# A change to a kernel

A Trainium2 kernel in raw Bass. Each change is traced through the code before it is run; then its result is given, and at the end why.

## The inputs

From the reference program:

~~~python
kernel_name = 'mk_prb_d1_jaxref_r8_47442a'
_drawn_inputs = setup_inputs
def setup_inputs(seed: int=0):
    np.random.seed(seed)
    _w = jnp.asarray
    def _L0_attn_setup():
        import jax, jax.numpy as jnp
        import numpy as np
        B, N, D_MODEL, H = (4, 256, 128, 16)
        key = jax.random.key(seed)
        k1, k2, k3 = jax.random.split(key, 3)
        x = jax.random.normal(k1, (B, N, D_MODEL), dtype=jnp.float32)
        Wqkv = jax.random.normal(k2, (3 * D_MODEL, D_MODEL), dtype=jnp.float32) * 0.02
        bqkv = jnp.zeros((3 * D_MODEL,), dtype=jnp.float32)
        Wo = jax.random.normal(k3, (D_MODEL, D_MODEL), dtype=jnp.float32) * 0.02
        bo = jnp.zeros((D_MODEL,), dtype=jnp.float32)
        return {'x': x, 'Wqkv': Wqkv, 'bqkv': bqkv, 'Wo': Wo, 'bo': bo}
    _L0_attn_in = _L0_attn_setup()
    def _L0_ffn_setup():
        import jax, jax.numpy as jnp
        import numpy as np
        B, S, E, H, NE, TOP_K = (4, 256, 128, 256, 8, 2)
        key = jax.random.key(seed)
        ks = jax.random.split(key, 5)
        s = 0.02
        return {'x': jax.random.normal(ks[0], (B, S, E), jnp.float32), 'w1': jax.random.normal(ks[1], (NE, E, H), jnp.float32) * s, 'b1': jnp.zeros((NE, H), jnp.float32), 'w2': jax.random.normal(ks[2], (NE, H, H), jnp.float32) * s, 'b2': jnp.zeros((NE, H), jnp.float32), 'w3': jax.random.normal(ks[3], (NE, H, E), jnp.float32) * s, 'b3': jnp.zeros((NE, E), jnp.float32), 'gate_w': jax.random.normal(ks[4], (E, NE), jnp.float32) * s, 'gate_b': jnp.zeros((NE,), jnp.float32)}
    _L0_ffn_in = _L0_ffn_setup()
    _d = {'L0_attn_x': _L0_attn_in['x'], 'L0_attn_Wqkv': _L0_attn_in['Wqkv'], 'L0_attn_bqkv': _L0_attn_in['bqkv'], 'L0_attn_Wo': _L0_attn_in['Wo'], 'L0_attn_bo': _L0_attn_in['bo'], 'L0_ffn_w1': _L0_ffn_in['w1'], 'L0_ffn_b1': _L0_ffn_in['b1'], 'L0_ffn_w2': _L0_ffn_in['w2'], 'L0_ffn_b2': _L0_ffn_in['b2'], 'L0_ffn_w3': _L0_ffn_in['w3'], 'L0_ffn_b3': _L0_ffn_in['b3'], 'L0_ffn_gate_w': _L0_ffn_in['gate_w'], 'L0_ffn_gate_b': _L0_ffn_in['gate_b']}
    _x0 = _d['L0_attn_x']
    _d['L0_attn_x'] = jax.random.normal(jax.random.fold_in(jax.random.key(seed), 1), (16, 512, 128), dtype=_x0.dtype)
    del _x0
    return _d
def setup_inputs(seed=0):
    import zlib
    import numpy as np
    out = dict(_drawn_inputs(seed))
    spreads = {'L0_attn_bqkv': (0.0, 0.357),
     'L0_attn_bo': (0.0, 0.1),
     'L0_ffn_b1': (0.0, 0.8),
     'L0_ffn_b2': (0.0, 0.8),
     'L0_ffn_b3': (0.0, 0.334),
     'L0_ffn_gate_b': (0.0, 0.474)}
    factors = {'L0_attn_Wqkv': 8.0,
     'L0_ffn_w1': 8.0,
     'L0_ffn_w2': 8.0,
     'L0_ffn_w3': 8.0,
     'L0_ffn_gate_w': 2.89}
    for name, (base, spread) in spreads.items():
        noise = np.random.default_rng([zlib.crc32(name.encode()), seed]).standard_normal(out[name].shape)
        drawn = base * np.exp(spread * noise) if base else spread * noise
        out[name] = jnp.asarray(drawn.astype(out[name].dtype))
    for name, factor in factors.items():
        out[name] = (out[name] * factor).astype(out[name].dtype)
    return out
~~~

## The kernel

This version passes the check below. Parts that the changes do not touch are left out, as marked.

~~~python
import concourse.bass as bass
from concourse import mybir
from contextlib import ExitStack
F32, BF16, I32, U32 = mybir.dt.float32, mybir.dt.bfloat16, mybir.dt.int32, mybir.dt.uint32
ALU, ACT, AX = mybir.AluOpType, mybir.ActivationFunctionType, mybir.AxisListType
P = 128
HEADS, HD = 16, 8
NB, SEQ, D = 16, 512, 128
CH = SEQ // P
TILES = NB * CH
NE, HID = 8, 256
SPLITS = 3
STACK = SPLITS * SPLITS * HD
SROWS = STACK + SPLITS
QUAD = 4
UNITS = HEADS // QUAD * CH
VW = 9 * HEADS + 24
SLOT = 256
ETILES = 72
WCOLS = HID + 2 * HID + 2 * D + D + 4
W2AT, W3AT, B3AT, BIAT = HID, 3 * HID, 3 * HID + 2 * D, 3 * HID + 3 * D
MOE0, MOE1, PER = 4, 10, 12
assert (MOE1 - MOE0) * PER == ETILES and ETILES * SLOT >= 2 * NB * SEQ + NE * (SLOT - 1)
EPS = 1e-5
SCALE = 1.0 / float(HD) ** 0.5
def build_block_kernel(nc, x, wq, wk, wv, wo, bq, bk, bv, bo, gate_w, gate_b, wall, ident, tri, iota, prio, out):
    with ExitStack() as ctx:
        def sb(name, shape, dt=F32):
            return ctx.enter_context(nc.sbuf_tensor(name, shape, dt))
        def sem(name):
            return ctx.enter_context(nc.semaphore(name))
        xn = sb("xn", [P, TILES, D])
        wq_s, wk_s, wv_s, wo_s = (sb(n, [P, P]) for n in ("wq_s", "wk_s", "wv_s", "wo_s"))
        bq_s, bk_s = sb("bq_s", [P, 1]), sb("bk_s", [P, 1])
        bv_s, bo_s = sb("bv_s", [P, D]), sb("bo_s", [P, D])
        gw_s, gb_s = sb("gw_s", [P, NE]), sb("gb_s", [P, NE])
        ident_s, ident_b = sb("ident_s", [P, P]), sb("ident_b", [P, P], BF16)
        prio_s, iota_s = sb("prio_s", [P, NE]), sb("iota_s", [P, ETILES])
        stats, small = sb("stats", [P, TILES, 6]), sb("small", [P, 6, TILES])
        gate1, gate2 = sb("gate1", [P, TILES]), sb("gate2", [P, TILES])
        slots = sb("slots", [P, 2, TILES], U32)
        etile = sb("etile", [P, ETILES], U32)
        xq_rows, xv_rows = sb("xq_rows", [P, CH, D]), sb("xv_rows", [P, CH, D])
        xqT, xvT = sb("xqT", [P, SEQ]), sb("xvT", [P, SEQ])
        qk_f, qk_r = sb("qk_f", [P, 2, SEQ]), sb("qk_r", [P, SEQ])
        parts = sb("parts", [P, 2, SPLITS, SEQ], BF16)
        qstack = [sb(f"qstack{i}", [P, HEADS, SEQ], BF16) for i in range(2)]
        kstack = [sb(f"kstack{i}", [P, HEADS, SEQ], BF16) for i in range(2)]
        v_s = [sb(f"v_s{i}", [P, CH, VW]) for i in range(2)]
        probs = sb("probs", [P, CH, QUAD, SEQ])
        mx, mr = sb("mx", [P, CH, HEADS]), sb("mr", [P, CH, HEADS])
# ... lines 52 to 59 left out
        xT = [sb(f"xT{i}", [P, SLOT]) for i in range(2)]
        h1, h2 = sb("h1", [P, 2, SLOT]), sb("h2", [P, 2, SLOT])
        ring = probs[:, :, :, :].rearrange("p a b c -> p (a b c)")
        def blocks(n, count):
            return ring[:, n * SEQ:(n + count) * SEQ]
        first_f = [qk_f] + [blocks(2 * g, 2).rearrange("p (s t) -> p s t", s=2) for g in range(2)]
        first_parts = [parts] + [blocks(4 + SPLITS * g, SPLITS).bitcast(BF16)
                                 .rearrange("p (s i t) -> p s i t", s=2, i=SPLITS) for g in range(2)]
        gate_xT = [blocks(10 + i, 1) for i in range(2)]
        flat = lambda a: a[:, :, :].rearrange("p c d -> p (c d)")
        wide = [w_e[i][:, k * SEQ:(k + 1) * SEQ] for i in range(3) for k in range(2)] + [flat(h2)]
        zeros = flat(h1)
        pair_b = flat(xs[0]).bitcast(BF16)
        tri_b, ones_b = flat(xs[1])[:, 0:64].bitcast(BF16), flat(xs[1])[:, 64:128].bitcast(BF16)
        tri_f = flat(xs[2])[:, 0:P]
        v3 = lambda a: a.rearrange("p (t e) -> p t e", e=NE)
        tok = lambda a: a[:, :, None].to_broadcast([P, TILES, NE])
        per_e = lambda a: a[:, None, :].to_broadcast([P, TILES, NE])
        col = [flat(ys[k // 4])[:, k % 4 * TILES:(k % 4 + 1) * TILES] for k in range(8)]
        logit, shifted, ex, w_gate = wide[0:4]
        picks, rank = wide[4:6], wide[6]
        counts, end, base = xT[0][:, 0:5 * NE], xT[1][:, 0:NE], xT[1][:, NE:2 * NE]
        gathered = [w_e[i][:, 0:2 * CH * D].rearrange("p (k d) -> p k d", d=D) for i in range(2)]
        outbuf = [w_e[2][:, i * CH * D:(i + 1) * CH * D].rearrange("p (c d) -> p c d", d=D) for i in range(2)]
        psS = ctx.enter_context(nc.psum_tensor("psS", [P, 4, 512], F32))
        psM = ctx.enter_context(nc.psum_tensor("psM", [P, 2, 512], F32))
        psV = ctx.enter_context(nc.psum_tensor("psV", [P, 512], F32))
        psX = ctx.enter_context(nc.psum_tensor("psX", [P, 512], F32))
        first_banks = [psM[:, 0, :], psM[:, 1, :], psX[:, :], psS[:, 3, :]]
        max_banks = first_banks[0:3]
        psMT = psX[:, 0:256].bitcast(BF16)
        stack_d = nc.dram_tensor("stack_rows", [2, 2, HEADS, STACK, SEQ], BF16, kind="Internal").ap()
        max_d = nc.dram_tensor("max_rows", [2, SPLITS * HEADS, SEQ], BF16, kind="Internal").ap()
        xs_d = nc.dram_tensor("slot_rows", [ETILES * SLOT, D], F32, kind="Internal").ap()
        ys_d = nc.dram_tensor("slot_outs", [ETILES * SLOT, D], F32, kind="Internal").ap()
        xs_v = xs_d.rearrange("(n p c) d -> n p (c d)", p=P, c=2)
        ys_v = ys_d.rearrange("(n p c) d -> n p (c d)", p=P, c=2)
        x_v = x.rearrange("b (p c) d -> b p (c d)", c=CH)
        out_v = out.rearrange("b (p c) d -> b p (c d)", c=CH)
        LN_GROUPS = 4
        s_const, s_zero, s_cst, s_zset = sem("s_const"), sem("s_zero"), sem("s_cst"), sem("s_zset")
        s_ones = sem("s_ones")
        ROWS = 16 * 2 * SPLITS
        CLEAR = 8 * P
        CONSTANTS = 16 * 14
        s_x = [sem(f"s_x{i}") for i in range(LN_GROUPS)]
        s_dve, s_pool = sem("s_dve"), sem("s_pool")
        s_var, s_sd = sem("s_var"), sem("s_sd")
        s_xn = sem("s_xn")
        s_gxt, s_gx, s_logit = sem("s_gxt"), sem("s_gx"), sem("s_logit")
        s_lread = sem("s_lread")
        s_gshift, s_gexp, s_gsum = sem("s_gshift"), sem("s_gexp"), sem("s_gsum")
        s_gdve, s_gpool = sem("s_gdve"), sem("s_gpool")
        s_etile = sem("s_etile")
        s_base = sem("s_base")
        s_pick, s_rank, s_ranked, s_slots = sem("s_pick"), sem("s_rank"), sem("s_ranked"), sem("s_slots")
        s_xqrow, s_xqt, s_xq = sem("s_xqrow"), sem("s_xqt"), sem("s_xq")
        s_xvrow, s_xvt, s_xv = sem("s_xvrow"), sem("s_xvt"), sem("s_xv")
        s_qp, s_kp, s_qf, s_kf = sem("s_qp"), sem("s_kp"), sem("s_qf"), sem("s_kf")
        s_part, s_rows = sem("s_part"), sem("s_rows")
        s_stack = [[sem(f"s_stack{i}{q}") for q in range(HEADS // QUAD)] for i in range(2)]
        s_vp, s_v = sem("s_vp"), sem("s_v")
        s_mxmm, s_mx, s_mp = sem("s_mxmm"), sem("s_mx"), sem("s_mp")
# ... lines 123 to 129 left out
        s_xs = [sem(f"s_xs{i}") for i in range(3)]
        s_yst = [sem(f"s_yst{i}") for i in range(3)]
        s_xt, s_xT, s_h1m, s_h1 = sem("s_xt"), sem("s_xT"), sem("s_h1m"), sem("s_h1")
        s_h2m, s_h2, s_ym, s_y = sem("s_h2m"), sem("s_h2"), sem("s_ym"), sem("s_y")
        s_gath = [sem(f"s_gath{i}") for i in range(2)]
        s_out = [sem(f"s_out{i}") for i in range(2)]
        AHEAD = 1
        s_half, s_comb = sem("s_half"), sem("s_comb")
        s_settled = sem("s_settled")
        MAX_UNITS = 15
        AUX = ["max_turn", "xv_turn", "pv_last", "xq_turn", "out0", "out1", "out2", "out3", "q_proj", "v_proj",
               "att_turn", "k_proj", "wo"]
        AUX_MOE = ["max_turn", "pv_last", "xq_turn", "xv_turn", "q_proj", "v_proj", "k_proj",
                   "out0", "out1", "out2", "out3", "att_turn", "wo"]
        def between(b, moe):
            if not moe:
                return [(a, None) for a in AUX if (has_qk(b) or a not in ("xq_turn", "q_proj", "k_proj"))
                        and (has_next(b) or a not in ("max_turn", "xv_turn", "v_proj"))]
            aux = [(a, None) for a in AUX_MOE]
# ... lines 149 to 158 left out
        def turned_out(c, moe):
            return (psV[:, :], psM[:, 1, :], psM[:, 0, :], psX[:, :])[c] if moe else psS[:, c, :]
        def settle(eng):
            eng.sem_inc(s_settled, 1)
        def has_qk(b):
            return not isinstance(b, int) or b + 3 < NB
        def has_next(b):
            return not isinstance(b, int) or b + 1 < NB
        COMBINED = {10: range(0, 3), 11: range(3, 6), 12: range(6, 8), 13: range(8, 10), 14: range(10, 12),
                    15: range(12, 15)}
        def combined(b):
            return COMBINED.get(b, range(0)) if isinstance(b, int) else range(0)
        def batches(eng, body, loop_first=True):
            if loop_first:
                with eng.Fori(0, MOE0 // 2) as i:
# ... lines 174 to 183 left out
        block = ctx.enter_context(nc.Block())
        @block.sync
        def _(sp):
            for dst, src in ((xn[:, 0:2 * CH, :].rearrange("p (b c) d -> p b (c d)", c=CH), x_v[0:2]),
                             (xn[:, 2 * CH:4 * CH, :].rearrange("p (b c) d -> p b (c d)", c=CH), x_v[2:4])):
                sp.dma_start(dst, src.rearrange("b p k -> p b k")).then_inc(s_x[0], 16)
            for dst, src in ((ident_s[:, :], ident), (wq_s[:, :], wq), (wk_s[:, :], wk), (wv_s[:, :], wv),
                             (wo_s[:, :], wo), (bq_s[:, :], bq), (bk_s[:, :], bk),
                             (bv_s[:, :], bv.partition_broadcast(P)), (bo_s[:, :], bo.partition_broadcast(P)),
                             (gw_s[:, :], gate_w), (gb_s[:, :], gate_b.partition_broadcast(P)),
                             (prio_s[:, :], prio.partition_broadcast(P)), (iota_s[:, :], iota.partition_broadcast(P)),
                             (tri_f, tri)):
                sp.dma_start(dst, src).then_inc(s_const, 16)
            for b in range(4, NB, 2):
                sp.dma_start(xn[:, CH * b:CH * (b + 2), :].rearrange("p (b c) d -> p b (c d)", c=CH),
                             x_v[b:b + 2].rearrange("b p k -> p b k")).then_inc(s_x[b // 4], 16)
            def clear(first, last):
                for r in range(first * CLEAR, last * CLEAR, CLEAR):
                    sp.dma_start(xs_d[r:r + CLEAR, :].rearrange("(p r) d -> p (r d)", p=P)
                                 .rearrange("p (i k) -> p i k", i=2),
                                 zeros[:, None, :].to_broadcast([P, 2, SEQ])).then_inc(s_zero, 16)
            def write_rows(g, pair, par, parts=parts):
                sp.wait_ge(s_part, 8 * (g + 1))
                settle(sp)
                if not isinstance(g, int) or g >= 2:
                    for q in range(HEADS // QUAD):
                        sp.wait_ge(s_stack[par][q], 32 * pair)
                for i in range(SPLITS):
                    for side in range(2):
# ... lines 213 to 217 left out
            def read_rows(par, q):
                for side, stack in ((0, qstack), (1, kstack)):
                    sp.dma_start(stack[par][0:STACK, QUAD * q:QUAD * (q + 1), :],
                                 stack_d[side, par, QUAD * q:QUAD * (q + 1)].rearrange("h r t -> r h t")).then_inc(s_stack[par][q], 16)
            def write_max(g, par):
                sp.wait_ge(s_mT, g + 1)
                sp.dma_start(max_d[par], mT[:, :]).then_inc(s_mw, 16)
            def read_max(g, par):
                sp.wait_ge(s_mw, 16 * (g + 1))
                sp.dma_start(qstack[par][STACK:SROWS, :, :],
                             max_d[par].rearrange("(s h) t -> s h t", s=SPLITS)).then_inc(s_mrow, 16)
            def expert_of(n):
                return sp.value_load(etile[0:1, bass.ds(n, 1)], min_val=0, max_val=NE - 1)
            def load_weights(e, t):
                sp.dma_start(w_e[t % 3][:, :], wall[bass.ds(e, 1)].rearrange("e p n -> (e p) n")) \
                    .then_inc(s_w[t % 3], 16)
            def load_rows(n, t):
                sp.dma_start(xs[t % 3][:, :, :].rearrange("p c d -> p (c d)"),
                             xs_v[bass.ds(n, 1)].rearrange("n p k -> (n p) k")).then_inc(s_xs[t % 3], 16)
# ... lines 237 to 299 left out
            def store_out(g):
                sp.wait_ge(s_comb, g + 1)
                sp.dma_start(out_v[g], outbuf[g % 2].rearrange("p c d -> p (c d)")).then_inc(s_out[g % 2], 16)
# ... lines 303 to 307 left out
        def _(pool):
# ... lines 309 to 326 left out
            def link(ins):
                done[0] += 1
                ins.then_inc(s_pool, 1)
                pool.wait_ge(s_pool, done[0])
            def over_experts(dst, src, last=link):
                four = flat(ys[2])[:, 0:4 * TILES].rearrange("p (t e) -> p t e", e=4)
                two = flat(xs[2])[:, P:P + 2 * TILES].rearrange("p (t e) -> p t e", e=2)
                link(pool.tensor_tensor(four, src[:, :, 0:4], src[:, :, 4:8], ALU.add))
                link(pool.tensor_tensor(two, four[:, :, 0:2], four[:, :, 2:4], ALU.add))
                last(pool.tensor_tensor(dst[:, :, None], two[:, :, 0:1], two[:, :, 1:2], ALU.add))
            def route():
                w, tmp = w_gate, wide[1]
                pool.wait_ge(s_gdve, 1)
                pool.tensor_tensor(v3(shifted), v3(logit), tok(col[0]), ALU.subtract).then_inc(s_gshift, 1)
                pool.wait_ge(s_gexp, 1)
                over_experts(col[1], v3(ex), lambda ins: ins.then_inc(s_gsum, 1))
                pool.wait_ge(s_gdve, 2)
                pool.tensor_tensor(v3(w), v3(ex), tok(col[2]), ALU.mult).then_inc(s_gpool, 1)
                for k in range(2):
                    pool.wait_ge(s_gdve, 3 + 2 * k)
                    pool.tensor_tensor(v3(rank), v3(rank), per_e(prio_s[:, :]), ALU.mult).then_inc(s_gpool, 1)
                    pool.wait_ge(s_gdve, 4 + 2 * k)
                    if k == 0:
                        link(pool.tensor_tensor(w, w, picks[0], ALU.subtract))
                        pool.tensor_tensor(w, w, picks[0], ALU.subtract).then_inc(s_gpool, 1)
                pool.tensor_tensor(pair_b, picks[0], picks[1], ALU.add).then_inc(s_pick, 1)
                in_tile, total = wide[0:2]
                pool.wait_ge(s_ranked, 3)
                a, b_, n = wide[2], wide[3], 1
                while n < TILES:
                    link(pool.tensor_scalar(b_[:, 0:n * NE], a[:, 0:n * NE], 1.0, 0.0, ALU.mult, ALU.add))
                    link(pool.tensor_tensor(b_[:, n * NE:], a[:, n * NE:], a[:, :-n * NE], ALU.add))
                    a, b_, n = b_, a, 2 * n
                link(pool.tensor_tensor(rank, a, total, ALU.subtract))
                link(pool.tensor_tensor(rank, rank, in_tile, ALU.add))
                pool.wait_ge(s_base, 1)
                link(pool.tensor_tensor(v3(rank), v3(rank), per_e(base), ALU.add))
                for k in range(2):
                    link(pool.tensor_tensor(tmp, picks[k], rank, ALU.mult))
                    over_experts(col[4 + k], v3(tmp))
                    ins = pool.tensor_scalar(slots[:, k, :], col[4 + k], 1.0, 0.0, ALU.mult, ALU.add)
                    if k == 0:
                        link(ins)
                ins.then_inc(s_slots, 1)
            def scatter(g):
                for t in range(CH * g, CH * (g + 1)):
                    for k in range(2):
                        pool.indirect_dma_start(
                            out=xs_d, out_offset=bass.IndirectOffsetOnAxis(ap=slots[:, k, t:t + 1], axis=0),
                            in_=xn[:, t, :], in_offset=None).then_inc(s_scat, 16)
            def gather(g):
                if g >= 2:
                    pool.wait_ge(s_comb, g - 1)
                for k in range(2):
                    for c in range(CH):
                        t = CH * g + c
                        pool.indirect_dma_start(
                            out=gathered[g % 2][:, CH * k + c, :], out_offset=None, in_=ys_d,
                            in_offset=bass.IndirectOffsetOnAxis(ap=slots[:, k, t:t + 1], axis=0)) \
                            .then_inc(s_gath[g % 2], 16)
# ... lines 387 to 389 left out
            pool.wait_ge(s_ones, 1)
            pool.memset(kstack[0][64:96, :, :], 1.0).then_inc(s_ones, 1)
            pool.wait_ge(s_ones, 2)
            for g in range(3):
                split(g, first_f[g], first_parts[g], True)
                if g == 0:
                    pool.memset(kstack[1][64:96, :, :], 1.0).then_inc(s_ones, 1)
                    pool.wait_ge(s_ones, 3)
                    pool.memset(v_s[1][:, :, :], 1.0).then_inc(s_ones, 1)
                    pool.wait_ge(s_ones, 4)
            def body(b, i, par, moe):
                if isinstance(b, int) and b < MOE0:
                    if b == 0:
                        route()
                        pool.wait_ge(s_slots, 1)
                        pool.wait_ge(s_zero, 16 * ETILES * SLOT // CLEAR)
                        pool.wait_ge(s_xn, LN_GROUPS)
                    else:
                        pool.wait_ge(s_res, AHEAD + b)
                    for g in range(4 * b, 4 * b + 4):
                        scatter(g)
                for g in combined(b):
                    if g == 0:
                        for i in range(3):
                            pool.wait_ge(s_yst[i], 16 * AHEAD + 16 * ETILES // 3)
                    gather(g)
                pool.wait_ge(s_xres, 16 * (b + 1))
                pool.tensor_tensor(xres[:, :, :], xres[:, :, :], bo_s[:, None, :].to_broadcast([P, CH, D]),
                                   ALU.add).then_inc(s_xb, 1)
                if has_qk(b):
                    split(b + 3)
# ... lines 421 to 424 left out
        def _(act):
            def deviation(i):
                act.wait_ge(s_var, i + 1)
                t0, t1 = TILES // LN_GROUPS * i, TILES // LN_GROUPS * (i + 1)
                act.activation(small[:, 3, t0:t1], small[:, 2, t0:t1], ACT.Sqrt).then_inc(s_sd, 1)
            def step(kind, t, b):
                if kind == "pv_last":
                    act.wait_ge(s_pvu, UNITS * (b + 1))
                    act.activation(ot[:, 3, :], psV[:, :], ACT.Copy).then_inc(s_ot, 1)
                elif kind == "xq_turn":
                    act.wait_ge(s_xqt, b + 4)
                    act.activation(xqT[:, :], psX[:, :], ACT.Copy).then_inc(s_xq, 1)
                elif kind == "q_proj":
                    act.wait_ge(s_qp, b + 4)
                    act.wait_ge(s_part, 8 * (b + 3))
                    act.activation(qk_f[:, 0, :], psM[:, 1, :], ACT.Identity, bias=bq_s[:, 0:1]).then_inc(s_qf, 1)
                elif kind == "k_proj":
                    act.wait_ge(s_kp, b + 4)
                    act.activation(qk_f[:, 1, :], psX[:, :], ACT.Identity, bias=bk_s[:, 0:1]).then_inc(s_kf, 1)
                elif kind == "att_turn":
                    act.wait_ge(s_att, b + 1)
                    act.activation(attT[:, :], psV[:, :], ACT.Copy).then_inc(s_attT, 1)
                elif kind in ("up", "mid"):
                    n = PER * (b - MOE0) + t
                    mm, done, bank, dst, at = (s_h1m, s_h1, 0, h1, BIAT) if kind == "up" else \
                        (s_h2m, s_h2, 1, h2, BIAT + 2)
                    act.wait_ge(mm, n + 1)
                    for c in range(2):
                        act.activation(dst[:, c, :], psS[:, bank, c * SLOT:(c + 1) * SLOT], ACT.Gelu,
                                       bias=w_e[t % 3][:, at + c:at + c + 1]).then_inc(done, 1)
            act.wait_ge(s_const, CONSTANTS)
            deviation(0)
            for g in range(3):
                act.wait_ge(s_xqt, g + 1)
                if g == 1:
                    act.wait_ge(s_vp, 1)
                act.activation(xqT[:, :], psS[:, g, :], ACT.Copy).then_inc(s_xq, 1)
                act.wait_ge(s_qp, g + 1)
                act.activation(first_f[g][:, 0, :], psM[:, 1, :], ACT.Identity, bias=bq_s[:, 0:1]).then_inc(s_qf, 1)
                act.wait_ge(s_kp, g + 1)
                act.activation(first_f[g][:, 1, :], psX[:, :], ACT.Identity, bias=bk_s[:, 0:1]).then_inc(s_kf, 1)
            for g in range(NB):
                if g % 4 == 0 and g // 4 + 1 < LN_GROUPS:
                    deviation(g // 4 + 1)
                act.wait_ge(s_gxt, g + 1)
                if g >= 2:
                    act.wait_ge(s_logit, g - 1)
                act.activation(gate_xT[g % 2], psS[:, g % 3, :], ACT.Copy).then_inc(s_gx, 1)
            act.wait_ge(s_gshift, 1)
            act.activation(ex, shifted, ACT.Exp).then_inc(s_gexp, 1)
            act.wait_ge(s_rank, 1)
            for dst, i in ((wide[0], 0), (wide[1], 1), (wide[2], 1)):
                act.activation(dst, psM[:, i, :], ACT.Copy).then_inc(s_ranked, 1)
            act.wait_ge(s_logit, NB)
            act.wait_ge(s_rows, 3 * ROWS)
            def body(b, i, par, moe):
                for u in range(UNITS):
                    for half in range(2):
                        act.wait_ge(s_st, 2 * UNITS * b + 2 * u + half + 1)
                        if u >= CH and half == 0:
                            act.wait_ge(s_pvu, UNITS * b + u - CH + 1)
                        act.activation(probs[:, u % CH, 2 * half:2 * half + 2, :],
                                       psS[:, 2 * half:2 * half + 2, :], ACT.Exp, scale=SCALE).then_inc(s_exp, 1)
                    if u % CH == 0 and u:
                        q = u // CH - 1
                        act.wait_ge(s_pvu, UNITS * b + CH * (q + 1))
                        act.activation(ot[:, q, :], psV[:, :], ACT.Copy).then_inc(s_ot, 1)
                for kind, t in between(b, moe):
                    step(kind, t, b)
            batches(act, body)
        @block.tensor
        def _(pe):
            def turn_rows(dst, rows, done):
                for c in range(CH):
                    mm = pe.transpose(dst[:, c * P:(c + 1) * P], rows[:, c, :], ident_s[:, :])
                mm.then_inc(done, 1)
            def max_tiles(g, pair, par, first, last):
                for i in range(first, last):
                    h, c = i // CH, i % CH
                    if i % (QUAD * CH) == 0:
                        pe.wait_ge(s_stack[par][h // QUAD], 32 * (pair + 1))
                    if i >= 3:
                        pe.wait_ge(s_mx, 4 * HEADS * g + i - 2)
                    pe.matmul(max_banks[i % 3], qstack[par][0:STACK, h, c * P:(c + 1) * P],
                              kstack[par][0:STACK, h, :], start=True, stop=True).then_inc(s_mxmm, 1)
            def pv_unit(b, par, u):
                q, kc = u // CH, u % CH
# ... lines 512 to 523 left out
            def step(kind, t, b, par, moe=False):
# ... lines 525 to 530 left out
                elif kind == "xv_turn":
                    pe.wait_ge(s_xvrow, 16 * (b + 1))
                    pe.wait_ge(s_mx, 4 * HEADS * (b + 2))
                    turn_rows(psM[:, 0, :], xv_rows, s_xvt)
                elif kind == "max_turn":
# ... lines 536 to 540 left out
                elif kind == "q_proj":
                    pe.wait_ge(s_xq, b + 4)
                    pe.matmul(psM[:, 1, :], wq_s[:, :], xqT[:, :], start=True, stop=True).then_inc(s_qp, 1)
                elif kind == "k_proj":
                    pe.matmul(psX[:, :], wk_s[:, :], xqT[:, :], start=True, stop=True).then_inc(s_kp, 1)
                elif kind == "v_proj":
                    pe.wait_ge(s_xv, b + 2)
# ... lines 548 to 601 left out
                        if t:
                            pe.wait_ge(s_y, AHEAD + n)
                        for c in range(2):
                            for k in range(2):
                                at = W3AT + k * D
                                mm = pe.matmul(psS[:, 3, c * P:(c + 1) * P], h2[:, k, c * P:(c + 1) * P],
                                               w[:, at:at + D], start=(k == 0), stop=(k == 1))
                        mm.then_inc(s_ym, 1)
            pe.wait_ge(s_const, CONSTANTS)
            pe.sem_inc(s_xvt, AHEAD)
            pe.wait_ge(s_xn, 1)
            for g in range(3):
                turn_rows(psS[:, g, :], xn[:, CH * g:CH * (g + 1), :], s_xqt)
            for g in range(3):
                pe.wait_ge(s_xq, g + 1)
                if g:
                    pe.wait_ge(s_qf, g)
                pe.matmul(psM[:, 1, :], wq_s[:, :], xqT[:, :], start=True, stop=True).then_inc(s_qp, 1)
                if g:
                    pe.wait_ge(s_kf, g)
                pe.matmul(psX[:, :], wk_s[:, :], xqT[:, :], start=True, stop=True).then_inc(s_kp, 1)
                if g == 0:
                    for c in range(CH):
                        mm = pe.matmul(psM[:, 0, c * P:(c + 1) * P], xqT[:, c * P:(c + 1) * P], wv_s[:, :],
                                       start=True, stop=True)
                    mm.then_inc(s_vp, 1)
            def gate(g):
                if g < NB:
                    if g % 4 == 0:
                        pe.wait_ge(s_xn, g // 4 + 1)
                    if g >= 3:
                        pe.wait_ge(s_gx, g - 2)
                    turn_rows(psS[:, g % 3, :], xn[:, CH * g:CH * (g + 1), :], s_gxt)
                if g:
                    pe.wait_ge(s_gx, g)
                    for c in range(CH):
                        at = NE * (CH * (g - 1) + c)
                        mm = pe.matmul(psV[:, at:at + NE], gate_xT[(g - 1) % 2][:, c * P:(c + 1) * P], gw_s[:, :],
                                       start=True, stop=True)
                    mm.then_inc(s_logit, 1)
            pe.wait_ge(s_v, 1)
            pe.wait_ge(s_qf, 3)
            pe.wait_ge(s_kf, 3)
            before = NB // 2 + 1
            for g in range(before):
                gate(g)
            for h in range(HEADS):
                if before + h <= NB:
                    gate(before + h)
                if h % QUAD == 0:
                    pe.wait_ge(s_stack[0][h // QUAD], 32)
                for c in range(CH):
                    if h:
                        pe.wait_ge(s_mx, CH * (h - 1) + c + 1)
                    pe.matmul(first_banks[c], qstack[0][0:STACK, h, c * P:(c + 1) * P],
                              kstack[0][0:STACK, h, :], start=True, stop=True).then_inc(s_mxmm, 1)
            pe.wait_ge(s_lread, 1)
            pe.wait_ge(s_cst, 1)
            step("max_turn", None, -1, 1)
            pe.wait_ge(s_pick, 1)
            pe.wait_ge(s_mx, 4 * HEADS)
            for i, m in enumerate((tri_b, ones_b)):
                mm = pe.matmul(psM[:, i, :], m, pair_b, start=True, stop=True)
            mm.then_inc(s_rank, 1)
            pe.wait_ge(s_ranked, 3)
            pe.wait_ge(s_mT, 1)
            def body(b, i, par, moe):
                if moe:
                    pe.wait_ge(s_y, AHEAD + PER * (b - MOE0))
                elif isinstance(b, int):
                    pe.wait_ge(s_y, AHEAD + ETILES)
                pe.wait_ge(s_mrow, 16 * (b + 1))
                tiles = [min(4 * HEADS, 4 * HEADS * u // MAX_UNITS) for u in range(UNITS + 1)]
                for u in range(UNITS):
                    q, kc = u // CH, u % CH
                    cuts = [min(tiles[u] + n, tiles[u + 1]) for n in range(3)] + [tiles[u + 1]]
                    for half in range(2):
                        if u:
                            pe.wait_ge(s_exp, 2 * UNITS * b + 2 * u + half - 1)
                        for j in range(2 * half, 2 * half + 2):
                            h = QUAD * q + j
                            mm = pe.matmul(psS[:, j, :], kstack[par][0:SROWS, h, kc * P:(kc + 1) * P],
                                           qstack[par][0:SROWS, h, :], start=True, stop=True)
                        mm.then_inc(s_st, 1)
                        if u == 0 and half == 0:
                            pe.wait_ge(s_v, b + 1)
                            pe.wait_ge(s_qf, min(b + 3, NB) if isinstance(b, int) else b + 3)
                            pe.wait_ge(s_kf, min(b + 3, NB) if isinstance(b, int) else b + 3)
                        if has_next(b):
                            max_tiles(b + 1, i + (par + 1) // 2, 1 - par, cuts[half], cuts[half + 1])
                    if u:
                        pv_unit(b, par, u - 1)
                    if has_next(b):
                        max_tiles(b + 1, i + (par + 1) // 2, 1 - par, cuts[2], cuts[3])
                for kind, t in between(b, moe):
                    step(kind, t, b, par, moe)
            batches(pe, body)
        @block.vector
        def _(dve):
            done = [0]
            def link(ins):
                done[0] += 1
                ins.then_inc(s_dve, 1)
                dve.wait_ge(s_dve, done[0])
            dve.sem_inc(s_res, AHEAD)
# ... lines 707 to 710 left out
            def layer_norm(i):
                t0, t1 = TILES // LN_GROUPS * i, TILES // LN_GROUPS * (i + 1)
                dve.wait_ge(s_x[i], 16 * 2)
                for t in range(t0, t1):
                    ins = dve.bn_stats(stats[:, t, :], xn[:, t, :])
                link(ins)
                st = stats[:, t0:t1, :]
                mean, tmp, var, sd, rstd, sq = (small[:, k, t0:t1] for k in range(6))
                dve.tensor_tensor(sq, st[:, :, 1], st[:, :, 4], ALU.subtract)
                dve.tensor_tensor(tmp, st[:, :, 2], st[:, :, 5], ALU.add)
                link(dve.tensor_tensor(mean, st[:, :, 1], st[:, :, 4], ALU.add))
                dve.tensor_scalar(mean, mean, 0.5, None, ALU.mult)
                link(dve.tensor_tensor(sq, sq, sq, ALU.mult))
                link(dve.tensor_scalar(sq, sq, 0.25, EPS, ALU.mult, ALU.add))
                dve.scalar_tensor_tensor(out=var, in0=tmp, scalar=1.0 / D, in1=sq, op0=ALU.mult,
                                         op1=ALU.add).then_inc(s_var, 1)
                dve.wait_ge(s_sd, i + 1)
                link(dve.reciprocal(rstd, sd))
                for t in range(t0, t1):
                    ins = dve.tensor_scalar(xn[:, t, :], xn[:, t, :], small[:, 0, t:t + 1], small[:, 4, t:t + 1],
                                            ALU.subtract, ALU.mult)
                ins.then_inc(s_xn, 1)
            def max_unit(g, h, banks=max_banks):
                for c in range(CH):
                    dve.wait_ge(s_mxmm, 4 * HEADS * g + CH * h + c + 1)
                    dve.reduce_max(mx[:, c, h:h + 1], banks[(CH * h + c) % len(banks)], AX.X).then_inc(s_mx, 1)
            def split_max(g):
                part = [mparts[:, :, HEADS * i:HEADS * (i + 1)] for i in range(SPLITS)]
                dve.wait_ge(s_mx, 4 * HEADS * (g + 1))
                dve.tensor_scalar(part[0], mx[:, :, :], -1.0, None, ALU.mult).then_inc(s_mp, 1)
                dve.wait_ge(s_mp, 4 * g + 1)
                dve.scalar_tensor_tensor(out=mr[:, :, :], in0=mx[:, :, :], scalar=-1.0, in1=part[0], op0=ALU.mult,
                                         op1=ALU.subtract).then_inc(s_mp, 1)
                dve.wait_ge(s_mp, 4 * g + 2)
                dve.tensor_copy(part[1], mr[:, :, :]).then_inc(s_mp, 1)
                dve.wait_ge(s_mp, 4 * g + 3)
                dve.tensor_tensor(part[2], mr[:, :, :], part[1], ALU.subtract).then_inc(s_mp, 1)
            def step(kind, t, b, par, moe=False):
                if kind == "xv_turn":
                    dve.wait_ge(s_xvt, b + 2)
                    dve.tensor_copy(xvT[:, :], psM[:, 0, :]).then_inc(s_xv, 1)
                elif kind == "max_turn":
                    dve.wait_ge(s_mt, b + 2)
                    if not (isinstance(b, int) and b < 0):
                        dve.wait_ge(s_mw, 16 * (b + 1))
                    dve.tensor_copy(mT[:, :], psMT[0:SPLITS * HEADS, :]).then_inc(s_mT, 1)
                elif kind == "v_proj":
                    dve.wait_ge(s_vp, b + 2)
                    v = v_s[1 - par][:, :, 0:9 * HEADS].rearrange("p c (h e) -> p c h e", e=9)[:, :, :, 0:HD]
                    dve.tensor_tensor(v, psM[:, 0, :].rearrange("p (c h e) -> p c h e", c=CH, e=HD),
                                      bv_s[:, None, :].to_broadcast([P, CH, D])
                                      .rearrange("p c (h e) -> p c h e", e=HD), ALU.add).then_inc(s_v, 1)
                elif kind in ("out0", "out1", "out2", "out3"):
                    c = int(kind[3])
                    src = turned_out(c, moe).rearrange("p (h e) -> p h e", e=32)
                    dve.wait_ge(s_outt, CH * b + c + 1)
                    dve.reciprocal(rden[:, c, :], src[:, :, HD]).then_inc(s_rd, 1)
                    dve.wait_ge(s_rd, CH * b + c + 1)
                    dve.tensor_tensor(att[:, c, :].rearrange("p (h e) -> p h e", e=HD), src[:, :, 0:HD],
                                      rden[:, c, :, None].to_broadcast([P, HEADS, HD]), ALU.mult).then_inc(s_norm, 1)
                elif kind == "wo":
                    dve.wait_ge(s_wo, b + 1)
                    dve.wait_ge(s_xb, b + 1)
                    if not (isinstance(b, int) and b >= MOE0):
                        scattered(b)
                    dve.tensor_tensor(xn[:, bass.ds(CH * b, CH), :], psV[:, :].rearrange("p (c d) -> p c d", d=D),
                                      xres[:, :, :], ALU.add).then_inc(s_res, 1)
                elif kind == "slot_turn":
                    n = PER * (b - MOE0) + t
                    dve.wait_ge(s_xt, n + 1)
                    dve.tensor_copy(xT[t % 2][:, :], psS[:, 2, 0:SLOT]).then_inc(s_xT, 1)
                elif kind == "down":
                    n = PER * (b - MOE0) + t
                    dve.wait_ge(s_ym, n + 1)
                    dve.wait_ge(s_yst[t % 3], 16 * AHEAD + 16 * (PER // 3 * (b - MOE0) + t // 3))
                    w = w_e[t % 3][:, B3AT:B3AT + D]
                    dve.tensor_tensor(ys[t % 3][:, :, :], psS[:, 3, 0:2 * D].rearrange("p (c d) -> p c d", d=D),
                                      w[:, None, :].to_broadcast([P, 2, D]), ALU.add).then_inc(s_y, 1)
            def scattered(b):
                if is_moe[0]:
                    dve.wait_ge(s_scat, 2 * 16 * TILES)
                else:
                    dve.wait_ge(s_scat, 2 * 16 * 4 * CH * (b + 1))
            is_moe = [False]
            ROUTED = (8, 10, 11, 12, 13, 15)
            def route(n):
                if n == 0:
                    dve.wait_ge(s_logit, NB)
                    dve.tensor_tensor(v3(logit), v3(psV[:, :]), per_e(gb_s[:, :]), ALU.add).then_inc(s_lread, 1)
                    dve.wait_ge(s_lread, 1)
                    dve.tensor_reduce(col[0], v3(logit), AX.X, ALU.max).then_inc(s_gdve, 1)
                elif n == 1:
                    dve.wait_ge(s_gsum, 1)
                    dve.reciprocal(col[2], col[1]).then_inc(s_gdve, 1)
                else:
                    k = n // 2 - 1
                    gate = (gate1, gate2)[k]
                    dve.wait_ge(s_gpool, n - 1)
                    if n % 2 == 0:
                        link(dve.tensor_reduce(gate[:, :], v3(w_gate), AX.X, ALU.max))
                        dve.tensor_tensor(v3(rank), v3(w_gate), tok(gate[:, :]), ALU.is_equal).then_inc(s_gdve, 1)
                    else:
                        link(dve.tensor_reduce(col[3], v3(rank), AX.X, ALU.max))
                        dve.tensor_tensor(v3(picks[k]), v3(rank), tok(col[3]), ALU.is_equal).then_inc(s_gdve, 1)
            def place_experts():
                dve.wait_ge(s_ranked, 2)
# ... lines 817 to 830 left out
                link(dve.tensor_tensor(base, end, counts[:, 0:NE], ALU.subtract))
                dve.tensor_scalar(base, base, float(SLOT), None, ALU.mult).then_inc(s_base, 1)
                c = stats[:, :, :].rearrange("p t k -> p (t k)")
                for t0 in range(0, ETILES, ETILES // 2):
# ... lines 835 to 840 left out
                    if t0 == 0:
                        link(ins)
                ins.then_inc(s_etile, 1)
            def combine(g):
                if g >= 2:
# ... lines 846 to 848 left out
                for k, gate in enumerate((gate1, gate2)):
                    for c in range(CH):
                        t = CH * g + c
                        before = xn[:, t, :] if k == 0 else outbuf[g % 2][:, c, :]
                        ins = dve.scalar_tensor_tensor(
                            out=outbuf[g % 2][:, c, :], in0=gathered[g % 2][:, CH * k + c, :],
                            scalar=gate[:, t:t + 1], in1=before, op0=ALU.mult, op1=ALU.add)
                    ins.then_inc((s_half, s_comb)[k], 1)
                    if k == 0:
                        dve.wait_ge(s_half, g + 1)
            layer_norm(0)
            dve.wait_ge(s_const, CONSTANTS)
            dve.tensor_copy(ident_b[:, :], ident_s[:, :])
            dve.tensor_copy(tri_b, tri_f)
            dve.memset(ones_b, 1.0).then_inc(s_cst, 1)
            dve.wait_ge(s_ones, 1)
            step("v_proj", None, -1, 1)
            for i in range(1, LN_GROUPS):
                layer_norm(i)
            for h in range(HEADS):
                max_unit(0, h, first_banks)
                if h in ROUTED:
                    route(ROUTED.index(h))
            split_max(0)
            step("max_turn", None, -1, 1)
            place_experts()
            dve.wait_ge(s_ones, 4)
            def body(b, i, par, moe):
                is_moe[0] = moe
                late = list(combined(b))
                for u in range(UNITS):
                    if has_next(b):
                        max_unit(b + 1, u)
                    if u in (5, 10) and late:
                        combine(late.pop(0))
                if has_next(b):
                    split_max(b + 1)
                for kind, t in between(b, moe):
                    step(kind, t, b, par, moe)
                    if kind == "out3" and late:
                        combine(late.pop(0))
            batches(dve, body)
            combine(NB - 1)
def kernel(**inputs):
# ... lines 893 to 907 left out
        b2.reshape(NE, 2, P).transpose(0, 2, 1)], axis=2)
# ... lines 909 to 919 left out
    args = [nc.dram_tensor(f"in_{n}", a.shape, F32, kind="ExternalInput").ap() for n, a in arrays.items()]
    out = nc.dram_tensor("out", x.shape, F32, kind="ExternalOutput").ap()
# ... lines 922 to 925 left out
~~~

## The check

Each version is built for the chip and then run in the instruction-level simulator with its race detector on. The run must end, and the outputs must be finite and agree with the reference within bounds. A version can fail by a data race, a semaphore race, a deadlock, NaN or inf, wrong values, a read of memory that it has not written, or a refusal by the build. The simulator fills memory that was never written with NaN and refuses most reads of bytes that still belong to an earlier tile. The race detector takes semaphore waits and drains, with what follows from them, as order. Queue order serves between TensorE's matmuls and transposes, except in the row-tile case below; on another engine it does not order a compute instruction's write after an earlier compute instruction's read, whatever the distance. It also counts as data races, when nothing orders them, two engines on one PSUM bank and 32-partition quadrant, reads included; two matmuls from different row tiles of one tiling mode into one bank and quadrant; and two Pool instructions in which different Q7 cores both read or both write the same 16 partitions, the cores being counted from each operand's start partition. A wait on an engine's compute instruction covers its earlier compute instructions. Most reads of SBUF or PSUM bytes last written under another tensor's name are refused, padding included.

## Change 1, to the kernel above

~~~diff
--- before.py
+++ after.py
@@ -33,7 +33,7 @@
         wq_s, wk_s, wv_s, wo_s = (sb(n, [P, P]) for n in ("wq_s", "wk_s", "wv_s", "wo_s"))
         bq_s, bk_s = sb("bq_s", [P, 1]), sb("bk_s", [P, 1])
         bv_s, bo_s = sb("bv_s", [P, D]), sb("bo_s", [P, D])
-        gw_s, gb_s = sb("gw_s", [P, NE]), sb("gb_s", [P, NE])
+        gw_s, gb_s = sb("gw_s", [P, 32]), sb("gb_s", [P, NE])
         ident_s, ident_b = sb("ident_s", [P, P]), sb("ident_b", [P, P], BF16)
         prio_s, iota_s = sb("prio_s", [P, NE]), sb("iota_s", [P, ETILES])
         stats, small = sb("stats", [P, TILES, 6]), sb("small", [P, 6, TILES])
@@ -66,6 +66,7 @@
         first_parts = [parts] + [blocks(4 + SPLITS * g, SPLITS).bitcast(BF16)
                                  .rearrange("p (s i t) -> p s i t", s=2, i=SPLITS) for g in range(2)]
         gate_xT = [blocks(10 + i, 1) for i in range(2)]
+        gate_T = [blocks(12 + i, 1) for i in range(2)]
         flat = lambda a: a[:, :, :].rearrange("p c d -> p (c d)")
         wide = [w_e[i][:, k * SEQ:(k + 1) * SEQ] for i in range(3) for k in range(2)] + [flat(h2)]
         zeros = flat(h1)
@@ -85,8 +86,7 @@
         psM = ctx.enter_context(nc.psum_tensor("psM", [P, 2, 512], F32))
         psV = ctx.enter_context(nc.psum_tensor("psV", [P, 512], F32))
         psX = ctx.enter_context(nc.psum_tensor("psX", [P, 512], F32))
-        first_banks = [psM[:, 0, :], psM[:, 1, :], psX[:, :], psS[:, 3, :]]
-        max_banks = first_banks[0:3]
+        max_banks = [psM[:, 0, :], psM[:, 1, :], psX[:, :]]
         psMT = psX[:, 0:256].bitcast(BF16)
         stack_d = nc.dram_tensor("stack_rows", [2, 2, HEADS, STACK, SEQ], BF16, kind="Internal").ap()
         max_d = nc.dram_tensor("max_rows", [2, SPLITS * HEADS, SEQ], BF16, kind="Internal").ap()
@@ -98,6 +98,7 @@
         out_v = out.rearrange("b (p c) d -> b p (c d)", c=CH)
         LN_GROUPS = 4
         s_const, s_zero, s_cst, s_zset = sem("s_const"), sem("s_zero"), sem("s_cst"), sem("s_zset")
+        s_gpad = sem("s_gpad")
         s_ones = sem("s_ones")
         ROWS = 16 * 2 * SPLITS
         CLEAR = 8 * P
@@ -107,7 +108,7 @@
         s_var, s_sd = sem("s_var"), sem("s_sd")
         s_xn = sem("s_xn")
         s_gxt, s_gx, s_logit = sem("s_gxt"), sem("s_gx"), sem("s_logit")
-        s_lread = sem("s_lread")
+        s_lt, s_ltt, s_lread = sem("s_lt"), sem("s_ltt"), sem("s_lread")
         s_gshift, s_gexp, s_gsum = sem("s_gshift"), sem("s_gexp"), sem("s_gsum")
         s_gdve, s_gpool = sem("s_gdve"), sem("s_gpool")
         s_etile = sem("s_etile")
@@ -136,6 +137,7 @@
         AHEAD = 1
         s_half, s_comb = sem("s_half"), sem("s_comb")
         s_settled = sem("s_settled")
+        GATES_FIRST = 13
         MAX_UNITS = 15
         AUX = ["max_turn", "xv_turn", "pv_last", "xq_turn", "out0", "out1", "out2", "out3", "q_proj", "v_proj",
                "att_turn", "k_proj", "wo"]
@@ -190,7 +192,7 @@
             for dst, src in ((ident_s[:, :], ident), (wq_s[:, :], wq), (wk_s[:, :], wk), (wv_s[:, :], wv),
                              (wo_s[:, :], wo), (bq_s[:, :], bq), (bk_s[:, :], bk),
                              (bv_s[:, :], bv.partition_broadcast(P)), (bo_s[:, :], bo.partition_broadcast(P)),
-                             (gw_s[:, :], gate_w), (gb_s[:, :], gate_b.partition_broadcast(P)),
+                             (gw_s[:, 0:NE], gate_w), (gb_s[:, :], gate_b.partition_broadcast(P)),
                              (prio_s[:, :], prio.partition_broadcast(P)), (iota_s[:, :], iota.partition_broadcast(P)),
                              (tri_f, tri)):
                 sp.dma_start(dst, src).then_inc(s_const, 16)
@@ -453,6 +455,11 @@
                         act.activation(dst[:, c, :], psS[:, bank, c * SLOT:(c + 1) * SLOT], ACT.Gelu,
                                        bias=w_e[t % 3][:, at + c:at + c + 1]).then_inc(done, 1)
             act.wait_ge(s_const, CONSTANTS)
+            def gate_out(i):
+                act.wait_ge(s_logit, 4 * (i + 1))
+                if i >= 2:
+                    act.wait_ge(s_ltt, i - 1)
+                act.activation(gate_T[i % 2], psV[:, :], ACT.Copy).then_inc(s_lt, 1)
             deviation(0)
             for g in range(3):
                 act.wait_ge(s_xqt, g + 1)
@@ -470,12 +477,15 @@
                 if g >= 2:
                     act.wait_ge(s_logit, g - 1)
                 act.activation(gate_xT[g % 2], psS[:, g % 3, :], ACT.Copy).then_inc(s_gx, 1)
+                if g % 4 == 0 and g:
+                    gate_out(g // 4 - 1)
+            gate_out(NB // 4 - 1)
             act.wait_ge(s_gshift, 1)
             act.activation(ex, shifted, ACT.Exp).then_inc(s_gexp, 1)
             act.wait_ge(s_rank, 1)
             for dst, i in ((wide[0], 0), (wide[1], 1), (wide[2], 1)):
                 act.activation(dst, psM[:, i, :], ACT.Copy).then_inc(s_ranked, 1)
-            act.wait_ge(s_logit, NB)
+            act.wait_ge(s_ltt, NB // 4)
             act.wait_ge(s_rows, 3 * ROWS)
             def body(b, i, par, moe):
                 for u in range(UNITS):
@@ -608,6 +618,7 @@
                                                w[:, at:at + D], start=(k == 0), stop=(k == 1))
                         mm.then_inc(s_ym, 1)
             pe.wait_ge(s_const, CONSTANTS)
+            pe.wait_ge(s_gpad, 1)
             pe.sem_inc(s_xvt, AHEAD)
             pe.wait_ge(s_xn, 1)
             for g in range(3):
@@ -632,30 +643,31 @@
                     if g >= 3:
                         pe.wait_ge(s_gx, g - 2)
                     turn_rows(psS[:, g % 3, :], xn[:, CH * g:CH * (g + 1), :], s_gxt)
-                if g:
+                if g and g <= NB:
+                    j, four = (g - 1) % 4, (g - 1) // 4
                     pe.wait_ge(s_gx, g)
+                    if j == 0 and four:
+                        pe.wait_ge(s_lt, four)
+                    pe.matmul(psV[32 * j:32 * (j + 1), :], gw_s[:, :], gate_xT[(g - 1) % 2], start=True, stop=True,
+                              tile_position=(0, 32 * j)).then_inc(s_logit, 1)
+                if 4 < g <= NB + 1 and g % 4 == 1:
+                    four = g // 4 - 1
+                    pe.wait_ge(s_lt, four + 1)
+                    if four:
+                        pe.wait_ge(s_lread, four)
                     for c in range(CH):
-                        at = NE * (CH * (g - 1) + c)
-                        mm = pe.matmul(psV[:, at:at + NE], gate_xT[(g - 1) % 2][:, c * P:(c + 1) * P], gw_s[:, :],
-                                       start=True, stop=True)
-                    mm.then_inc(s_logit, 1)
+                        mm = pe.transpose(psS[:, 3, c * P:(c + 1) * P], gate_T[four % 2][:, c * P:(c + 1) * P],
+                                          ident_s[:, :])
+                    mm.then_inc(s_ltt, 1)
             pe.wait_ge(s_v, 1)
             pe.wait_ge(s_qf, 3)
             pe.wait_ge(s_kf, 3)
-            before = NB // 2 + 1
-            for g in range(before):
+            for g in range(GATES_FIRST):
                 gate(g)
             for h in range(HEADS):
-                if before + h <= NB:
-                    gate(before + h)
-                if h % QUAD == 0:
-                    pe.wait_ge(s_stack[0][h // QUAD], 32)
-                for c in range(CH):
-                    if h:
-                        pe.wait_ge(s_mx, CH * (h - 1) + c + 1)
-                    pe.matmul(first_banks[c], qstack[0][0:STACK, h, c * P:(c + 1) * P],
-                              kstack[0][0:STACK, h, :], start=True, stop=True).then_inc(s_mxmm, 1)
-            pe.wait_ge(s_lread, 1)
+                gate(GATES_FIRST + h)
+                max_tiles(0, 0, 0, CH * h, CH * (h + 1))
+            pe.wait_ge(s_lread, NB // 4)
             pe.wait_ge(s_cst, 1)
             step("max_turn", None, -1, 1)
             pe.wait_ge(s_pick, 1)
@@ -730,10 +742,10 @@
                     ins = dve.tensor_scalar(xn[:, t, :], xn[:, t, :], small[:, 0, t:t + 1], small[:, 4, t:t + 1],
                                             ALU.subtract, ALU.mult)
                 ins.then_inc(s_xn, 1)
-            def max_unit(g, h, banks=max_banks):
+            def max_unit(g, h):
                 for c in range(CH):
                     dve.wait_ge(s_mxmm, 4 * HEADS * g + CH * h + c + 1)
-                    dve.reduce_max(mx[:, c, h:h + 1], banks[(CH * h + c) % len(banks)], AX.X).then_inc(s_mx, 1)
+                    dve.reduce_max(mx[:, c, h:h + 1], max_banks[(CH * h + c) % 3], AX.X).then_inc(s_mx, 1)
             def split_max(g):
                 part = [mparts[:, :, HEADS * i:HEADS * (i + 1)] for i in range(SPLITS)]
                 dve.wait_ge(s_mx, 4 * HEADS * (g + 1))
@@ -792,12 +804,17 @@
                 else:
                     dve.wait_ge(s_scat, 2 * 16 * 4 * CH * (b + 1))
             is_moe = [False]
-            ROUTED = (8, 10, 11, 12, 13, 15)
+            def read_logits(i):
+                dve.wait_ge(s_ltt, i + 1)
+                for j in range(4):
+                    dst = logit[:, NE * CH * (4 * i + j):NE * CH * (4 * i + j + 1)].rearrange("p (c e) -> p c e", e=NE)
+                    src = psS[:, 3, :].rearrange("p (c j e) -> p j c e", c=CH, j=4)[:, j, :, 0:NE]
+                    ins = dve.tensor_tensor(dst, src, gb_s[:, None, :].to_broadcast([P, CH, NE]), ALU.add)
+                ins.then_inc(s_lread, 1)
+            ROUTED = (4, 6, 7, 8, 9, 11)
             def route(n):
                 if n == 0:
-                    dve.wait_ge(s_logit, NB)
-                    dve.tensor_tensor(v3(logit), v3(psV[:, :]), per_e(gb_s[:, :]), ALU.add).then_inc(s_lread, 1)
-                    dve.wait_ge(s_lread, 1)
+                    dve.wait_ge(s_lread, NB // 4)
                     dve.tensor_reduce(col[0], v3(logit), AX.X, ALU.max).then_inc(s_gdve, 1)
                 elif n == 1:
                     dve.wait_ge(s_gsum, 1)
@@ -856,6 +873,7 @@
                     ins.then_inc((s_half, s_comb)[k], 1)
                     if k == 0:
                         dve.wait_ge(s_half, g + 1)
+            dve.memset(gw_s[:, NE:32], 0.0).then_inc(s_gpad, 1)
             layer_norm(0)
             dve.wait_ge(s_const, CONSTANTS)
             dve.tensor_copy(ident_b[:, :], ident_s[:, :])
@@ -865,8 +883,13 @@
             step("v_proj", None, -1, 1)
             for i in range(1, LN_GROUPS):
                 layer_norm(i)
+            for i in range(NB // 4):
+                if 4 * i + 5 < GATES_FIRST:
+                    read_logits(i)
             for h in range(HEADS):
-                max_unit(0, h, first_banks)
+                max_unit(0, h)
+                if (h + GATES_FIRST) % 4 == 1 and h + GATES_FIRST <= NB + 1:
+                    read_logits((h + GATES_FIRST) // 4 - 1)
                 if h in ROUTED:
                     route(ROUTED.index(h))
             split_max(0)
~~~

### Trace

1. The hunks, in order.
 - `gw_s` grows from [P, 8] to [P, 32].
 - `gate_T` is added: ring blocks 12 and 13 of `probs`.
 - `first_banks` (4 banks) goes; `max_banks` lists `psM` 0, `psM` 1 and `psX`.
 - Semaphores `s_gpad`, `s_lt`, `s_ltt` and the constant `GATES_FIRST = 13` are added.
 - The weight DMA now targets `gw_s[:, 0:NE]`.
 - ACT gains `gate_out(i)`, `psV` to `gate_T`; its wait `s_logit, NB` becomes `s_ltt, NB // 4`.
 - PE gains `s_gpad`; `gate` writes 32-partition strips of `psV`, then transposes into `psS` bank 3. First maxima go through `max_tiles`; `s_lread` is waited to 4.
 - DVE: `max_unit` uses three banks, `read_logits` is added, `ROUTED` moves earlier, `gw_s[:, 8:32]` is zeroed.

2. Operands of the new matmul. Stationary `gw_s` is K=128 by M=32, moving `gate_xT` is 128 by 512 fp32, and the output `psV[32j:32j+32, :]` is one bank, strip j, with `tile_position=(0, 32 * j)`. The Trainium skill's TensorE page says the column tile must match the output's start partition, at 0/32/64/96; j=0..3 gives exactly those. All four lie in row tile 0. `start=True` clears only the bank and quadrant written, so strips do not disturb one another.

3. Are the padded weights defined when PE reads them? Columns 0..7 come from the DMA counted in `s_const`; 8..31 from `dve.memset(gw_s[:, NE:32], 0.0)`, DVE's listed first printed step before `layer_norm(0)`. PE waits for both. The two writes are disjoint, both under the name `gw_s`, and strip rows 8..31 become finite zeros.

4. Does `gate_T` overlap something live? `probs` has 4*4=16 blocks of 512. `first_f` takes 0..3, `first_parts` 4..9, `gate_xT` 10 and 11, so 12 and 13 are free among the printed aliases. Exp in `body` later overwrites them, but ACT first waits `s_ltt` 4, after the last transpose. That wait also replaces `s_logit, NB`: `gate_out(3)` has already waited `s_logit` 16, so the `gate_xT` reads are covered.

5. `psV` and semaphore counts. `gate(g)` for g=1..16 gives one `s_logit` increment, total 16. First trip: gates 1..4 write strips 0..3; at g=4 ACT copies block 4, then `gate_out(0)` waits `s_logit` 4. Gate 4's matmul needs `s_gx` 4, from ACT's g=3, so no cycle. At gate 5, j=0 and four=1: PE waits `s_lt` 1 before rewriting strip 0. At gate 13, four=3 waits `s_lt` 3, produced at ACT's g=12 from `s_logit` 12. The last copy, after the ACT loop, needs gate 16, issued at h=3. Every whole-`psV` read is fenced from PE.

6. `gate_T` reuse: `gate_out(2)` waits `s_ltt` 1, meaning transpose group 0 is complete; `gate_out(3)` waits 2. Both protect the right half.

7. `psS` bank 3. Transposes occur at g=5, 9, 13, 17, with four=0, 1, 2, 3. Group four waits `s_lt` four+1, and `s_lread` four when nonzero. So PE does not touch bank 3 until DVE's preceding four reads end; `s_lread` is incremented on the last of them. Turned rows use banks 0..2 only. Before `body` writes bank 3, PE waits `s_lread` 4.

8. Could DVE and PE deadlock? DVE calls `read_logits(0)` and `(1)` only after `layer_norm(3)`. That needs `deviation(3)`, at ACT's g=8, which needs PE through gate 7 and `gate_out(0)`. Gate 5 asks `s_lt` 1, and gate 8 needs `s_xn` 3, from `layer_norm(2)`, whose `deviation(2)` sits at ACT's g=4. PE first needs `s_lread` at gate 9, value 1. ACT can then be in `deviation(3)`, fed by DVE's own variance step, which needs no PE. DVE finishes the norm, reads group 0, and gate 9 proceeds; `read_logits(1)` then sees `s_ltt` 2.

9. The interleaved part. At h=0 PE runs gate 13 (`s_lread` 2, available) and tiles 0..3; DVE runs `max_unit(0, 0)` then `read_logits(2)` because 13%4=1. At h=4 PE runs gate 17, needing `s_lt` 4 and `s_lread` 3; tile 15 at h=3 had waited `s_mx` 13, so DVE is past h=0. DVE's h=4 takes its maxima and then `read_logits(3)`. Gates 18..28 fail every condition and do nothing. `route(0)` at h=4 follows `read_logits(3)`, so its wait for 4 is satisfiable. Later `route` calls wait on Pool and ACT; ACT's `gate_out(3)` is released by gate 16 at h=3, ahead of `s_gshift`. Part of Pool's preceding work (`split`) is unseen.

10. Three banks for the first maxima. Tile i uses bank i%3 and waits `s_mx` i-2, exactly completion of tile i-3's reduction. For i=3 that is 1, for i=63 it is 61. DVE indexes `(CH * h + c) % 3`, the same. Tiles 0..2 rest on `s_v` 1, `s_qf` 3 and `s_kf` 3, still waited. `s_stack[0][q]` at 32 is waited at i=0, 16, 32, 48, replacing the removed waits. Before the rank matmuls PE waits `s_mx` 64. The `max_turn` lines are partly left out; `psX` was a first-phase bank before too, and `split_max` still waits 64.

11. Layout. `psV[32j+e, c*128+p]` is expert e, gate batch 4i+j. After transposing, bank 3 column c*128+32j+e at partition p holds it. `read_logits` splits (c j e) as 4, 4, 32 and takes e=0..7; the destination offset 8*4*(4i+j)+8c is tile 4(4i+j)+c, matching `v3`. Bias broadcasts as [P, 4, 8]. With i=3, j=3 it ends at 512, the whole width of `logit`.

12. `logit` is `w_e[0]`, now written before the maxima. Printed early aliases (`zeros` in `h1`, `tri_f` in `xs[2]`) are elsewhere. Pool reads it after `s_gdve` 1, and the reduction producing that waited `s_lread` 4. The later routing writes retain their waits. SBUF growth is 96 bytes per partition; the total cannot be formed.

13. Weighing. No printed line leaves a conflict, unmet count or undefined byte. The riskiest new access is the bank 3 transpose against DVE's reads, closed by `pe.wait_ge(s_lread, four)`; the column-tiled write over `psV` is closed by `pe.wait_ge(s_lt, four)`. Remaining doubt lies in left-out lines and builder acceptance of the strip matmul. The forecast is a pass.

Verdict before the run: it passes the check (chance of passing: 87 in 100).

### Result

The version passed the check.

## Why change 1 passed

A near version deadlocked:

~~~text
DeadlockException: Deadlock detected!
simulate(): machine quiescent with 32 timeline(s) still parked — deadlock:
  core 0 I-142: parked on SemWait { wait: SyncWait { sync_type: semaphore, id: 158, ant_name: Some("s_mT"), wait_mode: sem_ge_imm, wait_value: Some(1), wait_reg: None }, receive_overhead_ns: 0 }
  core 0 I-1454: parked on SemWait { wait: SyncWait { sync_type: semaphore, id: 124, ant_name: Some("s_gdve"), wait_mode: sem_ge_imm, wait_value: Some(4), wait_reg: None }, receive_overhead_ns: 35 }
[cut]
~~~

From that version to this one:

~~~diff
--- before.py
+++ after.py
@@ -138,5 +138,5 @@
         s_half, s_comb = sem("s_half"), sem("s_comb")
         s_settled = sem("s_settled")
-        GATES_FIRST = 9
+        GATES_FIRST = 13
         MAX_UNITS = 15
         AUX = ["max_turn", "xv_turn", "pv_last", "xq_turn", "out0", "out1", "out2", "out3", "q_proj", "v_proj",
@@ -651,5 +651,5 @@
                     pe.matmul(psV[32 * j:32 * (j + 1), :], gw_s[:, :], gate_xT[(g - 1) % 2], start=True, stop=True,
                               tile_position=(0, 32 * j)).then_inc(s_logit, 1)
-                if g > 4 and g % 4 == 1:
+                if 4 < g <= NB + 1 and g % 4 == 1:
                     four = g // 4 - 1
                     pe.wait_ge(s_lt, four + 1)
@@ -812,5 +812,5 @@
                     ins = dve.tensor_tensor(dst, src, gb_s[:, None, :].to_broadcast([P, CH, NE]), ALU.add)
                 ins.then_inc(s_lread, 1)
-            ROUTED = (8, 10, 11, 12, 13, 15)
+            ROUTED = (4, 6, 7, 8, 9, 11)
             def route(n):
                 if n == 0:
~~~

The break-prone place is the PE loop `gate(GATES_FIRST + h)`, which keeps calling `gate` after the 16 batches are done: g runs 13 to 28. At g = 21 and 25, `g % 4 == 1` holds again. `4 < g <= NB + 1` stops these calls at 17. Without it, g = 21 gives four = 4 and `pe.wait_ge(s_lt, four + 1)` asks for 5. `gate_out` runs only four times, three in the ACT loop and one after it, so `s_lt` ends at 4.

The near version had `g > 4 and g % 4 == 1` with `GATES_FIRST = 9`, so g ran 9 to 24 and met 21 at h = 12, before that trip's `max_tiles`. DVE's `max_unit(0, 12)` then lacks its tiles, and `route(3)`, placed at h = 12 by `ROUTED = (8, 10, 11, 12, 13, 15)`, never makes the fourth `s_gdve` increment. The message shows a wait for `s_gdve` 4, likely Pool's in `route`, and one for `s_mT` 1, likely `write_max` on SP. PE's own wait is not in the printed part.

The deciding rule comes from the code: a wait above a semaphore's final count never ends. Setting 13 without the bound would meet 21 at h = 8 (not run).

On a chip. No chip run of this version is shown, and a pass in the simulator leaves that open.

The trace in hindsight. The forecast was right, and step 9 decided it: "Gates 18..28 fail every condition" recounts correctly, since 21 and 25 exceed NB + 1 = 17. It did not say what the bound prevents, a wait for `s_lt` 5 against a final 4.

Step 3 is false in one detail: "first printed step" overlooks `dve.sem_inc(s_res, AHEAD)`, printed earlier; the memset still precedes `layer_norm(0)` and PE waits for it.

Step 12 is false in "now written before the maxima": only `read_logits(0)` and `read_logits(1)` come before them, while groups 2 and 3 are written after the maxima of h = 0 and h = 4, as step 9 says. The wait for `s_lread` 4 in `route(0)` covers all four groups.

Step 9 left Pool's `split` unseen and step 10 left `max_turn` partly unseen. The pass settles those for the simulator, along with step 13's doubt about the builder accepting the strip matmul.

To carry over. When a step is interleaved into a longer loop, run its index past the last useful trip, and check that every periodic condition in it is bounded so that no wait exceeds the semaphore's final count.
